# A change to a kernel

A Trainium2 kernel in Tile for eight cores. Each change is traced through the code before it is run; then its result is given, and at the end why.

## The inputs

From the reference program:

~~~python
kernel_name = 'mk_decoder_postln_d1_seqx_r8_268561'
~~~

The reference program's inputs, by name, type and shape, before any split over the cores:

~~~text
x: bfloat16 [16, 128, 256]
ctx_2048: bfloat16 [16, 128, 256]
L0_attn_Wq: bfloat16 [256, 256]
L0_attn_bq: bfloat16 [256]
L0_attn_Wk: bfloat16 [64, 256]
L0_attn_bk: bfloat16 [64]
L0_attn_Wv: bfloat16 [64, 256]
L0_attn_bv: bfloat16 [64]
L0_attn_Wo: bfloat16 [256, 256]
L0_attn_bo: bfloat16 [256]
L0_attn_q_gain: bfloat16 [16]
L0_xattn_time_decay: bfloat16 [256]
L0_xattn_time_first: bfloat16 [256]
L0_ffn_up_weight: bfloat16 [1024, 256]
L0_ffn_down_weight: bfloat16 [256, 1024]
L0_ffn_up_scale: bfloat16 [1024]
L0_ffn_down_scale: bfloat16 [256]
L0_ffn_output_scale: bfloat16 [1]
~~~

## The kernel

This version passes the check below.

~~~python
import numpy as np
import ml_dtypes
from concourse import mybir
from concourse.replica_groups import get_cc_xor_peer_info
BF = mybir.dt.bfloat16
F32 = mybir.dt.float32
ALU = mybir.AluOpType
ACTF = mybir.ActivationFunctionType
AX = mybir.AxisListType
BIG = -1.0e30
NEG = -1.0e38
BOUND_BITS = 0x41400000
def input_shard_spec():
    s = ("core_a", "core_b", "hbm")
    return {"x": (s, None, None), "ctx_2048": (s, None, None)}
def _consts():
    bf = ml_dtypes.bfloat16
    p = np.arange(128)
    inv = 1.0 / 10000.0 ** (np.arange(0, 16, 2, dtype=np.float32) / 16)
    fr = np.outer(p.astype(np.float32), inv).astype(np.float32)
    cos, sin = np.cos(fr), np.sin(fr)
    rope = np.zeros((128, 2, 20, 16), np.float32)
    rope[:, 0, :, :8] = cos[:, None]
    rope[:, 0, :, 8:] = cos[:, None]
    rope[:, 1, :, :8] = sin[:, None]
    rope[:, 1, :, 8:] = -sin[:, None]
    rope[:, :, 16:20] *= 4.0
    r = np.arange(64)
    im = np.zeros((128, 256), np.float32)
    im[:, 0:128] = np.eye(128)
    im[:, 128:192] = (p[:, None] % 64) == r[None]
    im[:, 192:256] = np.where((p[:, None] % 64) > r[None], BIG, 0.0)
    sel = np.zeros((8, 12, 128), np.float32)
    for pp in range(2):
        for gp in range(2):
            sel[pp * 4 + 2 * gp, pp * 2 + gp, 0:64] = 1.0
            sel[pp * 4 + 2 * gp + 1, pp * 2 + gp, 64:128] = 1.0
        for g in range(4):
            sel[pp * 4 + g, 4 + pp * 4 + g, :] = 1.0
    return {
        "im": im.astype(bf),
        "rope": rope.reshape(128, 640).astype(bf),
        "sel": sel.reshape(8, 1536).astype(bf),
    }
def kernel(tc, ins, outs):
    nc = tc.nc
    out = outs[0]
    cst = {k: nc.inline_tensor(v, name="c_" + k) for k, v in _consts().items()}
    V, S, G, T = nc.vector, nc.scalar, nc.gpsimd, nc.tensor
    ld, la, lg = nc.sync.dma_start, nc.scalar.dma_start, nc.gpsimd.dma_start
    inp = {k: v[:] for k, v in ins.items()}
    with tc.sbuf_pool(name="cp", bufs=1) as cp, tc.sbuf_pool(name="wk", bufs=2) as wk, \
            tc.psum_pool(name="ps", bufs=2) as ps, tc.manual_schedule():
        im = cp.tile([128, 256], BF, name="im")
        ident = im[:, 0:128]
        xt = cp.tile([128, 2, 256], BF, name="xt")
        ct = cp.tile([128, 2, 256], BF, name="ct")
        wq = cp.tile([128, 2, 256], BF, name="wq")
        wkv = cp.tile([128, 256], BF, name="wkv")
        wo = cp.tile([128, 2, 256], BF, name="wo")
        up = cp.tile([128, 8, 256], BF, name="up")
        dn = cp.tile([128, 2, 1024], BF, name="dn")
        rope = cp.tile([128, 2, 20, 16], BF, name="rope")
        sel = cp.tile([128, 12, 128], BF, name="sel")
        brow = cp.tile([128, 640], BF, name="brow")
        rows = cp.tile([4, 128], BF, name="rows")
        gain = cp.tile([128, 16], BF, name="gain")
        usb = cp.tile([128, 1024], BF, name="usb")
        dsb = cp.tile([128, 256], BF, name="dsb")
        osb = cp.tile([128, 1], BF, name="osb")
        chk = cp.tile([1, 272], BF, name="chk")
        big = cp.tile([1, 1], F32, name="big")
        tk = [cp.tile([128, 1088], BF, name=f"tk{b}") for b in range(2)]
        warm = cp.tile([128, 512], BF, name="warm")
        V.memset(warm[:], 0.0)
        V.memset(brow[:], 0.0)
        def spin(n, cols=512):
            pw = ps.tile([128, 512], F32, tag="sc", name="pw")
            for i in range(n):
                T.matmul(pw[:, 0:cols], lhsT=warm[:, 0:128], rhs=warm[:, 0:cols], start=True, stop=True)
        spin(6)
        ld(out=xt[:], in_=inp["x"].rearrange("b p d -> p b d"))
        la(out=wq[:], in_=inp["L0_attn_Wq"].rearrange("(t p) d -> p t d", p=128))
        lg(out=wkv[64:128, :], in_=inp["L0_attn_Wv"])
        ld(out=im[:], in_=cst["im"][:])
        ld(out=chk[:, 0:16], in_=inp["L0_attn_q_gain"].unsqueeze(0))
        ld(out=chk[:, 16:272], in_=inp["L0_xattn_time_first"].unsqueeze(0))
        la(out=wkv[0:64, :], in_=inp["L0_attn_Wk"])
        lg(out=brow[0:1, 256:320], in_=inp["L0_attn_bk"].unsqueeze(0))
        lg(out=brow[0:1, 320:384], in_=inp["L0_attn_bv"].unsqueeze(0))
        ld(out=brow[0:1, 0:256], in_=inp["L0_attn_bq"].unsqueeze(0))
        S.preload_act_table_set("natural_log_exp_and_others")
        ld(out=rope[:].rearrange("p a h d -> p (a h d)"), in_=cst["rope"][:])
        ld(out=gain[:], in_=inp["L0_attn_q_gain"].partition_broadcast(128))
        ld(out=wo[:], in_=inp["L0_attn_Wo"].rearrange("(t p) d -> p t d", p=128))
        ld(out=up[:], in_=inp["L0_ffn_up_weight"].rearrange("(t p) d -> p t d", p=128))
        ld(out=usb[:], in_=inp["L0_ffn_up_scale"].partition_broadcast(128))
        ld(out=dn[:], in_=inp["L0_ffn_down_weight"].rearrange("(t p) d -> p t d", p=128))
        ld(out=ct[:], in_=inp["ctx_2048"].rearrange("b p d -> p b d"))
        ld(out=dsb[:], in_=inp["L0_ffn_down_scale"].partition_broadcast(128))
        ones = cp.tile([128, 128], BF, name="ones")
        V.memset(ones[:], 1.0)
        eps = cp.tile([128, 2], F32, name="eps")
        V.memset(eps[:, 0:1], 16 * 1.1920929e-07)
        V.memset(eps[:, 1:2], 1e-5)
        nm = [cp.tile([128, 2, 128], BF, name=f"nm{b}") for b in range(2)]
        ka = [cp.tile([128, 4, 64], BF, name=f"ka{b}") for b in range(2)]
        kb = [cp.tile([128, 4, 128], BF, name=f"kb{b}") for b in range(2)]
        va = [cp.tile([128, 2, 2, 17], BF, name=f"va{b}") for b in range(2)]
        vb = [cp.tile([128, 4, 17], BF, name=f"vb{b}") for b in range(2)]
        V.memset(sel[:], 0.0)
        lg(out=sel[0:8].rearrange("p a k -> p (a k)"), in_=cst["sel"][:])
        for b in range(2):
            V.memset(nm[b][:], 0.0)
            V.memset(tk[b][:, 512:1088], 0.0)
            V.memset(kb[b][64:128, :, 0:64], 0.0)
            V.memset(va[b][:], 0.0)
            V.memset(va[b][0:64, :, 0, 16:17], 1.0)
            V.memset(va[b][64:128, :, 1, 16:17], 1.0)
            V.memset(vb[b][:, :, 16:17], 1.0)
        xT = [cp.tile([128, 2, 192], BF, name=f"xT{b}") for b in range(2)]
        wT = cp.tile([128, 2, 384], BF, name="wT")
        for b in range(2):
            pt = ps.tile([128, 2, 128], BF, tag="tp", name="pt")
            for t in range(2):
                T.transpose(pt[:, t, :], xt[:, b, t * 128:(t + 1) * 128], ident)
            V.tensor_copy(out=xT[b][:, :, 64:192], in_=pt[:])
            V.tensor_copy(out=xT[b][:, :, 0:64], in_=pt[:, :, 0:64])
        V.tensor_reduce(out=big[:], in_=chk[:], axis=AX.X, op=ALU.max, apply_absolute_value=True)
        for t in range(2):
            pt = ps.tile([128, 384], BF, tag=("sc", "st")[t], name="pt")
            for e in range(2):
                T.transpose(pt[:, e * 128:(e + 1) * 128], wq[:, e, t * 128:(t + 1) * 128], ident)
            T.transpose(pt[:, 256:384], wkv[:, t * 128:(t + 1) * 128], ident)
            S.copy(out=wT[:, t, :], in_=pt[:])
        for b in range(2):
            for c in range(2):
                V.tensor_copy(out=tk[b][:, c * 512:c * 512 + 512].rearrange("p (j x) -> p j x", x=128)[:, :, 64:128],
                              in_=im[:, 128 + c * 64:192 + c * 64].unsqueeze(1).to_broadcast([128, 4, 64]))
        for c in range(2):
            V.tensor_mul(out=rope[:, c, 0:16, :], in0=rope[:, c, 0:16, :],
                         in1=gain[:].unsqueeze(2).to_broadcast([128, 16, 16]))
        qkb = [cp.tile([128, 20, 16], BF, name=f"qkb{b}") for b in range(2)]
        pqs = []
        def project():
            pqs.clear()
            for b in range(2):
                pq = ps.tile([128, 320], F32, tag="acc", name="pq")
                T.matmul(pq[:], lhsT=xT[b][:, 0, 64:192], rhs=wT[:, 0, 0:320], start=True, stop=False)
                T.matmul(pq[:], lhsT=xT[b][:, 1, 64:192], rhs=wT[:, 1, 0:320], start=False, stop=False)
                T.matmul(pq[:], lhsT=ones[:], rhs=brow[:, 0:320], start=False, stop=True)
                pqs.append(pq)
        def project_v():
            pv = ps.tile([128, 2, 2, 64], F32, tag="st", name="pv")
            for b in range(2):
                for h, lo in enumerate((64, 0)):
                    for t in range(2):
                        T.matmul(pv[:, b, h, :], lhsT=xT[b][:, t, lo:lo + 128], rhs=wT[:, t, 320:384], start=(t == 0), stop=False)
                    T.matmul(pv[:, b, h, :], lhsT=ones[:], rhs=brow[:, 320:384], start=False, stop=True)
            pqs.append(pv)
        def head_norm(b):
            pq = pqs[b]
            sq = wk.tile([128, 320], F32, name="sq")
            ss = wk.tile([128, 20], F32, name="ss")
            rr = wk.tile([128, 20], F32, name="rr")
            t1 = wk.tile([128, 20, 16], BF, name="t1")
            t2 = wk.tile([128, 20, 16], BF, name="t2")
            (S.copy if b else V.tensor_copy)(out=qkb[b][:].rearrange("p h d -> p (h d)"), in_=pq[:])
            yield
            S.activation(out=sq[:], in_=qkb[b][:].rearrange("p h d -> p (h d)"), func=ACTF.Square)
            G.tensor_mul(out=t2[:, :, 0:8], in0=qkb[b][:, :, 8:16], in1=rope[:, 1, :, 0:8])
            G.tensor_mul(out=t2[:, :, 8:16], in0=qkb[b][:, :, 0:8], in1=rope[:, 1, :, 8:16])
            yield
            for part in range(2):
                if part == 0:
                    V.tensor_mul(out=t1[:], in0=qkb[b][:], in1=rope[:, 0])
                else:
                    V.tensor_reduce(out=ss[:], in_=sq[:].rearrange("p (h d) -> p h d", d=16), axis=AX.X, op=ALU.add)
                    S.activation(out=rr[:], in_=ss[:], func=ACTF.Ln, bias=eps[:, 0:1])
                    S.activation(out=rr[:], in_=rr[:], func=ACTF.Exp, scale=-0.5)
                yield
            V.tensor_add(out=t1[:], in0=t1[:], in1=t2[:])
            yield
            V.tensor_mul(
                out=tk[b][:, 512:1088].rearrange("p (g x) -> p g x", x=144)[:, :, 0:16],
                in0=t1[:, 16:20, :],
                in1=rr[:, 16:20].unsqueeze(2).to_broadcast([128, 4, 16]))
            yield
            V.tensor_mul(
                out=tk[b][:, 0:512].rearrange("p (j x) -> p j x", j=4)[:, :, 0:64]
                    .rearrange("p j (g d) -> p g j d", g=4),
                in0=t1[:, 0:16, :].rearrange("p (g j) d -> p g j d", g=4),
                in1=rr[:, 0:16].rearrange("p (g j) -> p g j", g=4).unsqueeze(3).to_broadcast([128, 4, 4, 16]))
            yield
        def v_copy(b):
            pv = pqs[2]
            cpy = S.copy
            cpy(out=vb[b][:, :, 0:16], in_=pv[:, b, 0].rearrange("p (g d) -> p g d", d=16))
            for i in range(2):
                cpy(out=va[b][i * 64:(i + 1) * 64, :, i, 0:16],
                    in_=pv[i * 64:(i + 1) * 64, b, 1].rearrange("p (a i d) -> p a i d", i=2, d=16)[:, :, i, :])
        qT = [cp.tile([128, 2, 4, 64], BF, name=f"qT{b}") for b in range(2)]
        def k_transpose(b):
            pk = ps.tile([128, 4, 128], BF, tag="tp", name="pk")
            for g in range(4):
                T.transpose(pk[:, g, :], tk[b][:, 512 + g * 128:640 + g * 128], ident)
            cpy = V.tensor_copy if b else S.copy
            cpy(out=ka[b][:], in_=pk[:, :, 0:64])
            cpy(out=kb[b][:, :, 64:128], in_=pk[:, :, 64:128])
            V.tensor_copy(out=kb[b][0:64, :, 0:64], in_=ka[b][0:64, :, :])
        def q_transpose(b):
            pj = ps.tile([128, 4, 128], BF, tag="tp", name="pj")
            for j in range(4):
                T.transpose(pj[:, j, :], tk[b][:, j * 128:(j + 1) * 128], ident)
            V.tensor_copy(out=qT[b][:].rearrange("p c j q -> p j c q"), in_=pj[:].rearrange("p j (c q) -> p j c q", c=2))
        def layernorm(src, dst, act):
            st = wk.tile([128, 6], F32, tag="st6", name="st")
            mv = wk.tile([128, 2], F32, tag="mv", name="mv")
            rs = wk.tile([128, 3], F32, tag="rs", name="rs")
            V.bn_stats(out=st[:], in_=src)
            V.bn_aggr(out=mv[:], in_=st[:])
            S.activation(out=rs[:, 0:1], in_=mv[:, 1:2], func=ACTF.Ln, bias=eps[:, 1:2])
            S.activation(out=rs[:, 0:1], in_=rs[:, 0:1], func=ACTF.Exp, scale=-0.5)
            yield
            if act:
                V.tensor_scalar_mul(out=rs[:, 1:2], in0=mv[:, 0:1], scalar1=-1.0)
                S.activation(out=rs[:, 2:3], in_=rs[:, 1:2], func=ACTF.Identity, scale=rs[:, 0:1])
                S.activation(out=dst, in_=src, func=ACTF.Identity, scale=rs[:, 0:1], bias=rs[:, 2:3])
            else:
                V.tensor_scalar(out=dst, in0=src, scalar1=mv[:, 0:1], scalar2=rs[:, 0:1],
                                op0=ALU.subtract, op1=ALU.mult)
        x1 = [cp.tile([128, 256], BF, name=f"x1{b}") for b in range(2)]
        woT = cp.tile([128, 2, 256], BF, name="woT")
        def attention(b):
            pa_ = ps.tile([128, 2, 4, 64], F32, tag="sc", name="pa_")
            for p in range(2):
                T.matmul(pa_[:, p], lhsT=qT[b][:, 0, 2 * p:2 * p + 2, :], rhs=ka[b][:], start=True, stop=True)
            V.tensor_reduce(out=nm[b][:, 0, 0:8].rearrange("p (a g) -> p a g", a=2), in_=pa_[:], axis=AX.X,
                            op=ALU.max, negate=True)
            yield
            pb0 = ps.tile([128, 4, 128], F32, tag="sc", name="pb0")
            T.matmul(pb0[:], lhsT=qT[b][:, 1, 0:2, :], rhs=kb[b][:], start=True, stop=True)
            V.tensor_reduce(out=nm[b][:, 1, 0:4], in_=pb0[:], axis=AX.X, op=ALU.max, negate=True)
            yield
            for part in ("sc", "st"):
                if part == "st":
                    pst = ps.tile([128, 2, 4, 64], F32, tag="st", name="pst")
                    for gp in range(2):
                        T.matmul(pst[:, gp], lhsT=ka[b][:, 2 * gp:2 * gp + 2, :], rhs=qT[b][:, 0],
                                 start=(gp == 0), stop=False)
                else:
                    pb1 = ps.tile([128, 4, 128], F32, tag="sc", name="pb1")
                    T.matmul(pb1[:], lhsT=qT[b][:, 1, 2:4, :], rhs=kb[b][:], start=True, stop=True)
                    V.tensor_reduce(out=nm[b][:, 1, 4:8], in_=pb1[:], axis=AX.X, op=ALU.max, negate=True)
                yield
            pm = ps.tile([128, 128], BF, tag="tp", name="pm")
            mt0 = wk.tile([128, 128], BF, tag="mt0", name="mt0")
            T.transpose(pm[:], nm[b][:, 0, :], ident)
            S.copy(out=mt0[:], in_=pm[:])
            psb = [ps.tile([128, 2, 4, 64], F32, tag="st", name="psb0")]
            for i in range(2):
                T.matmul(psb[0][:, i], lhsT=kb[b][:, i, :], rhs=qT[b][:, 1], start=(i == 0), stop=False)
            for gp in range(2):
                for p in range(2):
                    T.matmul(pst[:, gp, 2 * p:2 * p + 2, :], lhsT=sel[:, p * 2 + gp, :], rhs=mt0[:],
                             start=False, stop=(gp == 1 and p == 1))
            pe = wk.tile([128, 2, 4, 64], BF, tag="pea", name="pe")
            S.activation(out=pe[:], in_=pst[:], func=ACTF.Exp)
            yield
            pm = ps.tile([128, 128], BF, tag="tp", name="pm")
            mt1 = wk.tile([128, 128], BF, tag="mt1", name="mt1")
            T.transpose(pm[:], nm[b][:, 1, :], ident)
            S.copy(out=mt1[:], in_=pm[:])
            yield
            pes = []
            for gp in range(2):
                if gp:
                    psb.append(ps.tile([128, 2, 4, 64], F32, tag="st", name="psb1"))
                    for i in range(2):
                        T.matmul(psb[gp][:, i], lhsT=kb[b][:, 2 * gp + i, :], rhs=qT[b][:, 1], start=(i == 0), stop=False)
                for i in range(2):
                    for p in range(2):
                        T.matmul(psb[gp][:, i, 2 * p:2 * p + 2, :], lhsT=sel[:, 4 + p * 4 + 2 * gp + i, :], rhs=mt1[:],
                                 start=False, stop=(i == 1 and p == 1))
                pb = wk.tile([128, 2, 4, 64], BF, tag=f"peb{gp}", name="pb")
                S.activation(out=pb[:], in_=psb[gp][:], func=ACTF.Exp)
                pes.append(pb)
                yield
            yield from finish_attention(b, pe, pes)
        def finish_attention(b, pe, pes):
            po = ps.tile([128, 2, 2, 4, 17], F32, tag="acc", name="po")
            for gp in range(2):
                for p in range(2):
                    T.matmul(po[:, 0, p, 2 * gp:2 * gp + 2, :], lhsT=pe[:, gp, 2 * p:2 * p + 2, :],
                             rhs=va[b][:, gp], start=True, stop=True)
            for gp in range(2):
                for i in range(2):
                    for p in range(2):
                        T.matmul(po[:, 1, p, 2 * gp + i, :], lhsT=pes[gp][:, i, 2 * p:2 * p + 2, :],
                                 rhs=vb[b][:, 2 * gp + i, :], start=True, stop=True)
            pov = po[:].rearrange("q c p g d -> q (c p g) d")
            rec = wk.tile([128, 16], F32, name="rec")
            V.reciprocal(out=rec[:], in_=pov[:, :, 16])
            on = wk.tile([128, 2, 128], BF, name="on")
            V.tensor_mul(out=on[:].rearrange("q c (h d) -> q (c h) d", d=16), in0=pov[:, :, 0:16],
                         in1=rec[:].unsqueeze(2).to_broadcast([128, 16, 16]))
            yield
            pa = ps.tile([128, 256], F32, tag="acc", name="pa")
            T.matmul(pa[:], lhsT=ident, rhs=xt[:, b, :], start=True, stop=False)
            T.matmul(pa[:], lhsT=ones[:], rhs=brow[:, 384:640], start=False, stop=False)
            pt = ps.tile([128, 2, 128], BF, tag="tp", name="pt")
            for c in range(2):
                T.transpose(pt[:, :, c * 64:(c + 1) * 64], on[:, c, :], ident)
            oT = wk.tile([128, 2, 128], BF, name="oT")
            V.tensor_copy(out=oT[:], in_=pt[:])
            T.matmul(pa[:], lhsT=oT[:, 0, :], rhs=woT[:, 0, :], start=False, stop=False)
            T.matmul(pa[:], lhsT=oT[:, 1, :], rhs=woT[:, 1, :], start=False, stop=True)
            yield
            yield from layernorm(pa[:], x1[b][:], False)
            yield
        def bounded_attention(b):
            es = []
            for part in range(3):
                pst = ps.tile([128, 2, 4, 64], F32, tag="sc", name="pst")
                for i in range(2):
                    if part == 0:
                        T.matmul(pst[:, i], lhsT=ka[b][:, 2 * i:2 * i + 2, :], rhs=qT[b][:, 0], start=True, stop=True)
                    else:
                        T.matmul(pst[:, i], lhsT=kb[b][:, 2 * part - 2 + i, :], rhs=qT[b][:, 1], start=True, stop=True)
                pe = wk.tile([128, 2, 4, 64], BF, tag=f"fpe{part}", name="pe")
                S.activation(out=pe[:], in_=pst[:], func=ACTF.Exp)
                es.append(pe)
                yield
            yield from finish_attention(b, es[0], es[1:])
        upT = cp.tile([128, 2, 8, 128], BF, name="upT")
        dnT = cp.tile([128, 8, 256], BF, name="dnT")
        dsc = cp.tile([128, 256], BF, name="dsc")
        def prep_up():
            for t in range(2):
                for hh in range(2):
                    pt = ps.tile([128, 4, 128], BF, tag="st", name="pt")
                    for i in range(4):
                        T.transpose(pt[:, i, :], up[:, hh * 4 + i, t * 128:(t + 1) * 128], ident)
                    yield
                    sl = upT[:, t, hh * 4:hh * 4 + 4, :]
                    S.activation(out=sl, in_=pt[:], func=ACTF.Sign)
                    G.tensor_mul(out=sl, in0=sl, in1=usb[:, hh * 512:hh * 512 + 512].rearrange("p (a b) -> p a b", a=4))
                    yield
        def prep_dn():
            G.tensor_mul(out=dsc[:], in0=dsb[:], in1=osb[:].to_broadcast([128, 256]))
            for hh in range(4):
                pt = ps.tile([128, 2, 256], BF, tag="st", name="pt")
                for i in range(2):
                    for t in range(2):
                        h = hh * 2 + i
                        T.transpose(pt[:, i, t * 128:(t + 1) * 128], dn[:, t, h * 128:(h + 1) * 128], ident)
                yield
                sl = dnT[:, hh * 2:hh * 2 + 2, :]
                S.activation(out=sl, in_=pt[:], func=ACTF.Sign)
                G.tensor_mul(out=sl, in0=sl, in1=dsc[:].unsqueeze(1).to_broadcast([128, 2, 256]))
                yield
        ctT = [cp.tile([128, 2, 128], BF, name=f"ctT{b}") for b in range(2)]
        cols = cp.tile([128, 4], F32, name="cols")
        edec = cp.tile([128, 2], F32, name="edec")
        ccp = cp.tile([128, 2], F32, name="ccp")
        ccn = cp.tile([128, 2], F32, name="ccn")
        wneg = cp.tile([128, 2, 128], F32, name="wneg")
        G.memset(wneg[:], 0.0)
        wdec = cp.tile([128, 2, 130], F32, name="wdec")
        unr = cp.tile([128, 2], F32, name="unr")
        fdec = cp.tile([128, 2], F32, name="fdec")
        G.memset(wdec[:], 0.0)
        def prep_ct():
            for b in range(2):
                pt = ps.tile([128, 2, 128], BF, tag="tp", name="pt")
                for t in range(2):
                    T.transpose(pt[:, t, :], ct[:, b, t * 128:(t + 1) * 128], ident)
                V.tensor_copy(out=ctT[b][:], in_=pt[:])
        def clear():
            G.memset(every[1][:, 1:, :], 0.0)
        def prep_decay():
            pt = ps.tile([128, 4], BF, tag="tp", name="pt")
            T.transpose(pt[:], rows[:], ident[0:4, 0:4])
            S.copy(out=cols[:], in_=pt[:])
            S.activation(out=edec[:], in_=cols[:, 0:2], func=ACTF.Exp)
            G.tensor_sub(out=ccp[:], in0=edec[:], in1=cols[:, 2:4])
            G.tensor_sub(out=ccn[:], in0=cols[:, 2:4], in1=edec[:])
            for t in range(2):
                G.tensor_scalar(out=wneg[:, t, :], in0=wneg[:, t, :], scalar1=edec[:, t:t + 1], scalar2=-1.0,
                                op0=ALU.add, op1=ALU.mult)
                G.memset(wneg[:, t, 127:128], NEG)
        def bounded_decay():
            pt = ps.tile([128, 4], BF, tag="tp", name="pt")
            T.transpose(pt[:], rows[:], ident[0:4, 0:4])
            S.activation(out=edec[:], in_=pt[:, 0:2], func=ACTF.Exp)
            S.mul(out=unr[:], in_=pt[:, 2:4], mul=-1.0)
            S.activation(out=fdec[:], in_=edec[:], func=ACTF.Exp, scale=-1.0)
            for t in range(2):
                G.tensor_scalar_add(out=wdec[:, t, 1:129], in0=wdec[:, t, 1:129], scalar1=fdec[:, t:t + 1])
        wop = cp.tile([128, 2, 2, 128], BF, name="wop")
        def permute_wo():
            for e in range(2):
                for a in range(2):
                    G.tensor_copy(out=wop[:, e, :, a * 64:a * 64 + 64].rearrange("p x (g d) -> p x g d", g=4),
                                  in_=wo[:, e, :].rearrange("p (g a x d) -> p a x g d", g=4, a=2, x=2)[:, a])
        def prep_wo():
            for jj in range(2):
                pt = ps.tile([128, 256], BF, tag="st", name="pt")
                for e in range(2):
                    T.transpose(pt[:, e * 128:(e + 1) * 128], wop[:, e, jj, :], ident)
                V.tensor_copy(out=woT[:, jj, :], in_=pt[:])
        x2 = [cp.tile([128, 256], BF, name=f"x2{b}") for b in range(2)]
        z = [cp.tile([128, 257], F32, name=f"z{b}") for b in range(2)]
        ab = [cp.tile([128, 2, 258], BF, name=f"ab{b}") for b in range(2)]
        for b in range(2):
            G.memset(z[b][:, 0:1], NEG)
            G.memset(ab[b][:, :, 0:2], 0.0)
        def wkv_layer(b):
            vT = ctT[b][:].rearrange("p t s -> p (t s)")
            pt = ps.tile([128, 256], BF, tag="tp", name="pt")
            for t in range(2):
                T.transpose(pt[:, t * 128:(t + 1) * 128], x1[b][:, t * 128:(t + 1) * 128], ident)
            V.tensor_tensor_scan(out=z[b][:, 1:257], data0=pt[:], data1=wneg[:].rearrange("p t s -> p (t s)"),
                                 initial=NEG, op0=ALU.max, op1=ALU.add)
            d1 = wk.tile([128, 256], F32, name="d1")
            V.tensor_sub(out=d1[:], in0=z[b][:, 0:256], in1=pt[:])
            yield
            m1 = wk.tile([128, 2, 256], F32, name="m1")
            m2 = wk.tile([128, 2, 256], F32, name="m2")
            V.tensor_scalar_min(out=m1[:, 0, :], in0=d1[:], scalar1=0.0)
            V.tensor_scalar(out=m1[:, 1, :], in0=d1[:], scalar1=0.0, scalar2=-1.0, op0=ALU.max, op1=ALU.mult)
            ex = wk.tile([128, 2, 256], BF, name="ex")
            ey = wk.tile([128, 2, 256], BF, name="ey")
            for t in range(2):
                sl = slice(t * 128, (t + 1) * 128)
                S.activation(out=m2[:, 0, sl], in_=d1[:, sl], func=ACTF.Relu, bias=ccn[:, t:t + 1], scale=-1.0)
            S.activation(out=ex[:], in_=m1[:], func=ACTF.Exp)
            yield
            for t in range(2):
                sl = slice(t * 128, (t + 1) * 128)
                S.activation(out=m2[:, 1, sl], in_=d1[:, sl], func=ACTF.Relu, bias=ccp[:, t:t + 1])
            S.activation(out=ey[:], in_=m2[:], func=ACTF.Exp, scale=-1.0)
            ev = wk.tile([128, 256], BF, name="ev")
            ew = wk.tile([128, 256], BF, name="ew")
            V.tensor_tensor_scan(out=ab[b][:, 0, 2:258], data0=ex[:, 0, :], data1=ex[:, 1, :], initial=0.0,
                                 op0=ALU.mult, op1=ALU.add)
            V.tensor_mul(out=ev[:], in0=ex[:, 1, :], in1=vT)
            V.tensor_tensor_scan(out=ab[b][:, 1, 2:258], data0=ex[:, 0, :], data1=ev[:], initial=0.0,
                                 op0=ALU.mult, op1=ALU.add)
            G.tensor_mul(out=ew[:], in0=ey[:, 1, :], in1=vT)
            yield
            nd = wk.tile([128, 2, 256], BF, name="nd")
            rc = wk.tile([128, 256], F32, name="rc")
            rb = wk.tile([128, 256], BF, name="rb")
            V.tensor_mul(out=nd[:, 0, :], in0=ab[b][:, 0, 1:257], in1=ey[:, 0, :])
            V.tensor_add(out=nd[:, 0, :], in0=nd[:, 0, :], in1=ey[:, 1, :])
            S.activation(out=rc[:], in_=nd[:, 0, :], func=ACTF.Ln)
            S.activation(out=rb[:], in_=rc[:], func=ACTF.Exp, scale=-1.0)
            V.tensor_mul(out=nd[:, 1, :], in0=ab[b][:, 1, 1:257], in1=ey[:, 0, :])
            V.tensor_add(out=nd[:, 1, :], in0=nd[:, 1, :], in1=ew[:])
            pa = ps.tile([128, 256], F32, tag="acc", name="pa")
            T.matmul(pa[:], lhsT=ident, rhs=x1[b][:], start=True, stop=False)
            yield
            y = wk.tile([128, 256], BF, name="y")
            V.tensor_mul(out=y[:], in0=nd[:, 1, :], in1=rb[:])
            for t in range(2):
                T.matmul(pa[:, t * 128:(t + 1) * 128], lhsT=y[:, t * 128:(t + 1) * 128], rhs=ident,
                         start=False, stop=(t == 1))
            yield
            yield from layernorm(pa[:], x2[b][:], False)
            yield
        exq = [cp.tile([128, 2, 130], BF, name=f"exq{b}") for b in range(2)]
        evq = [cp.tile([128, 2, 130], BF, name=f"evq{b}") for b in range(2)]
        st2 = [cp.tile([128, 2, 2, 130], BF, name=f"st2{b}") for b in range(2)]
        for b in range(2):
            G.memset(exq[b][:], 0.0)
            G.memset(evq[b][:], 0.0)
        def bounded_wkv(b):
            pt = ps.tile([128, 2, 128], BF, tag="tp", name="pt")
            for t in range(2):
                T.transpose(pt[:, t, :], x1[b][:, t * 128:(t + 1) * 128], ident)
            ek = wk.tile([128, 2, 128], BF, tag="ek", name="ek")
            ev = wk.tile([128, 2, 128], BF, tag="evf", name="ev")
            for t in range(2):
                S.activation(out=exq[b][:, t, 1:129], in_=pt[:, t, :], func=ACTF.Exp, bias=unr[:, t:t + 1])
            S.activation(out=ek[:], in_=pt[:], func=ACTF.Exp)
            yield
            flat = wdec[:].rearrange("p t s -> p (t s)")
            V.tensor_mul(out=evq[b][:, :, 1:129], in0=exq[b][:, :, 1:129], in1=ctT[b][:])
            V.tensor_tensor_scan(out=st2[b][:, 0].rearrange("p t s -> p (t s)"), data0=flat,
                                 data1=exq[b][:].rearrange("p t s -> p (t s)"), initial=0.0, op0=ALU.mult, op1=ALU.add)
            V.tensor_mul(out=ev[:], in0=ek[:], in1=ctT[b][:])
            yield
            den = wk.tile([128, 2, 128], BF, tag="den", name="den")
            num = wk.tile([128, 2, 128], BF, tag="num", name="num")
            rc = wk.tile([128, 2, 128], F32, tag="frc", name="rc")
            rb = wk.tile([128, 2, 128], BF, tag="frb", name="rb")
            V.tensor_add(out=den[:], in0=st2[b][:, 0, :, 0:128], in1=ek[:])
            S.activation(out=rc[:], in_=den[:], func=ACTF.Ln)
            S.activation(out=rb[:], in_=rc[:], func=ACTF.Exp, scale=-1.0)
            V.tensor_tensor_scan(out=st2[b][:, 1].rearrange("p t s -> p (t s)"), data0=flat,
                                 data1=evq[b][:].rearrange("p t s -> p (t s)"), initial=0.0, op0=ALU.mult, op1=ALU.add)
            V.tensor_add(out=num[:], in0=st2[b][:, 1, :, 0:128], in1=ev[:])
            pa = ps.tile([128, 256], F32, tag="acc", name="pa")
            T.matmul(pa[:], lhsT=ident, rhs=x1[b][:], start=True, stop=False)
            yield
            y = wk.tile([128, 2, 128], BF, tag="fy", name="y")
            V.tensor_mul(out=y[:], in0=num[:], in1=rb[:])
            for t in range(2):
                T.matmul(pa[:, t * 128:(t + 1) * 128], lhsT=y[:, t, :], rhs=ident, start=False, stop=(t == 1))
            yield
            yield from layernorm(pa[:], x2[b][:], False)
            yield
        lg(out=brow[0:1, 384:640], in_=inp["L0_attn_bo"].unsqueeze(0))
        lg(out=rows[0:2, :], in_=inp["L0_xattn_time_decay"].rearrange("(a p) -> a p", p=128))
        lg(out=rows[2:4, :], in_=inp["L0_xattn_time_first"].rearrange("(a p) -> a p", p=128))
        lg(out=osb[:], in_=inp["L0_ffn_output_scale"].partition_broadcast(128))
        mine = [cp.tile([128, 256], BF, name=f"mine{b}") for b in range(2)]
        every = [cp.tile([128, 8, 256], BF, name=f"every{b}") for b in range(2)]
        def ffn_layer(b):
            pt = ps.tile([128, 2, 128], BF, tag="tp", name="pt")
            for t in range(2):
                T.transpose(pt[:, t, :], x2[b][:, t * 128:(t + 1) * 128], ident)
            xT2 = wk.tile([128, 2, 128], BF, name="xT2")
            V.tensor_copy(out=xT2[:], in_=pt[:])
            pa = ps.tile([128, 256], F32, tag="acc", name="pa")
            T.matmul(pa[:], lhsT=ident, rhs=x2[b][:], start=True, stop=False)
            yield
            hd = wk.tile([128, 8, 128], BF, name="hd")
            phs = []
            for hh in range(2):
                ph = ps.tile([128, 4, 128], F32, tag=("sc", "st")[hh], name="ph")
                for i in range(4):
                    h = hh * 4 + i
                    T.matmul(ph[:, i, :], lhsT=upT[:, 0, h, :], rhs=xT2[:, 0, :], start=True, stop=False)
                    T.matmul(ph[:, i, :], lhsT=upT[:, 1, h, :], rhs=xT2[:, 1, :], start=False, stop=True)
                phs.append(ph)
            S.activation(out=hd[:, 0:4, :], in_=phs[0][:], func=ACTF.Relu)
            yield
            V.tensor_scalar_max(out=hd[:, 4:8, :], in0=phs[1][:], scalar1=0.0)
            yield
            for h in range(8):
                T.matmul(pa[:], lhsT=hd[:, h, :], rhs=dnT[:, h, :], start=False, stop=(h == 7))
            yield
            yield from layernorm(pa[:], mine[b][:], False)
            yield
        def emit(order, attn, wkv_, decay):
            gens = {"pu": prep_up(), "pd": prep_dn()}
            for b in range(2):
                gens.update({f"hn{b}": head_norm(b), f"a{b}": attn(b), f"w{b}": wkv_(b), f"f{b}": ffn_layer(b)})
            project()
            once = {"v0": lambda: v_copy(0), "v1": lambda: v_copy(1), "k0": lambda: k_transpose(0),
                    "k1": lambda: k_transpose(1), "q0": lambda: q_transpose(0), "q1": lambda: q_transpose(1),
                    "wo": prep_wo, "wp": permute_wo, "dc": decay, "ct": prep_ct, "me": clear,
                    "pv": project_v}
            for name in order.split():
                if name[:2] in ("pu", "pd") and len(name) == 2:
                    next(gens[name], None)
                    next(gens[name], None)
                elif name in ("Pu", "Pd"):
                    next(gens[name.lower()], None)
                elif name[0] == "s":
                    spin(int(name[1:]))
                elif name in once:
                    once.pop(name)()
                else:
                    next(gens[name], None)
            assert not once and all(next(g, 0) == 0 for g in gens.values())
        flag = nc.values_load(big[:].bitcast(mybir.dt.int32), min_val=0, max_val=0x7fffffff)
        with tc.If(flag < BOUND_BITS, preferred_fallthrough_block=True) as cmp:
            emit("""
                hn0 hn1 hn0 hn1 pv hn0 hn1 v0 hn0 v1 hn0 hn1 wp Pu hn0 hn0 hn1 k0 q0 s1 hn1 hn1 Pu a0 a0 k1 q1 a0 wo ct a1 a0 a1 a1 dc
                a0 pu a1 a0 pu a0 w0 pu a1 w0 a1 w0 a1 pd w1 w0 pd w1 w0 pd w1 w0 pd w1 f0 w1 me
                f0 w1 f0 f1 f0 f1 f0 f1 f0 f1 f1 f1
            """, bounded_attention, bounded_wkv, bounded_decay)
        with cmp.Else():
            emit("""
                pv wp hn0 hn0 hn0 wo hn1 hn0 pu pu hn1 hn0 hn0 hn1 hn0 hn1 k0 q0 pu pu hn1 hn1 v0 v1 me hn1 a0 a0 k1 a0 q1 a0 a0
                a1 dc a0 a0 a0 a1 a1 ct a0 a1 a1 a0 a1 a1 a0 a1 a0 a1 w0 a1 w0 a1 w0 pd pd a1
                w0 w1 pd w0 w1 w0 w1 pd w0 f0 w1 f0 w1 f0 w1 f0 w1 f1 f0 f1 f0 f1 f1 f1 f1
            """, attention, wkv_layer, prep_decay)
        with tc.collective(replica_groups=[list(range(8))], shared_outs=[every[0][:], every[1][:]], sems=2) as cc_:
            inc = cc_.remote_dma_broadcast_einops(every[0][:], mine[0][:], remote_sem=cc_.sems[0],
                                                  repeat="R p f -> S p R f")
            cc_.wait_inc(cc_.sems[0], inc, acquire=[every[0][:]])
            for arm in tc.SwitchCoreId([mybir.EngineType.Pool], n=128):
                rank = arm.logical % 8
                base = arm.logical - rank
                if rank:
                    to = get_cc_xor_peer_info(arm.logical, rank, node_id_4=arm.node_id_4)
                    cc_.remote_dma(every[1][:, rank, :], mine[1][:], remote_sem=cc_.sems[1], pid=to.peer_pid,
                                   routing_id=to.peer_routing_id, dma_engine_mask=to.peer_dma_mask)
                else:
                    total = sum(bin(get_cc_xor_peer_info(base + r, r, node_id_4=arm.node_id_4).peer_dma_mask).count("1")
                                for r in range(1, 8))
                    cc_.wait_inc(cc_.sems[1], total, acquire=[every[1][:, 1:, :]])
        view = out[:].rearrange("(r b) p d -> b p r d", b=2)
        for h in range(2):
            (nc.sync, nc.scalar)[h].dma_start(out=view[0, :, 4 * h:4 * h + 4, :], in_=every[0][:, 4 * h:4 * h + 4, :])
        nc.sync.dma_start(out=view[1, :, 0, :], in_=mine[1][:])
        nc.sync.dma_start(out=view[1, :, 1:5, :], in_=every[1][:, 1:5, :])
        nc.scalar.dma_start(out=view[1, :, 5:8, :], in_=every[1][:, 5:8, :])
~~~

## The check

Each version is built for the chip and then run in the instruction-level simulator with its race detector on. The run must end, and the outputs must be finite and agree with the reference within bounds. A version can fail by a data race, a semaphore race, a deadlock, NaN or inf, wrong values, a read of memory that it has not written, or a refusal by the build. The simulator fills memory that was never written with NaN and refuses most reads of bytes that still belong to an earlier tile. Tile gives a tile its slot at its first write; tiles of one tag take their slots in the order in which the code first writes them, while other ready work may be reordered; a deadlock over slots is found when the kernel is built.

## Change 1, to the kernel above

~~~diff
--- before.py
+++ after.py
@@ -298,6 +298,14 @@
                     for p in range(2):
                         T.matmul(po[:, 1, p, 2 * gp + i, :], lhsT=pes[gp][:, i, 2 * p:2 * p + 2, :],
                                  rhs=vb[b][:, 2 * gp + i, :], start=True, stop=True)
+            def residual():
+                pa = ps.tile([128, 256], F32, tag="acc", name="pa")
+                T.matmul(pa[:], lhsT=ident, rhs=xt[:, b, :], start=True, stop=False)
+                T.matmul(pa[:], lhsT=ones[:], rhs=brow[:, 384:640], start=False, stop=False)
+                return pa
+            if b == 0:
+                pa = residual()
+            yield
             pov = po[:].rearrange("q c p g d -> q (c p g) d")
             rec = wk.tile([128, 16], F32, name="rec")
             V.reciprocal(out=rec[:], in_=pov[:, :, 16])
@@ -305,14 +313,14 @@
             V.tensor_mul(out=on[:].rearrange("q c (h d) -> q (c h) d", d=16), in0=pov[:, :, 0:16],
                          in1=rec[:].unsqueeze(2).to_broadcast([128, 16, 16]))
             yield
-            pa = ps.tile([128, 256], F32, tag="acc", name="pa")
-            T.matmul(pa[:], lhsT=ident, rhs=xt[:, b, :], start=True, stop=False)
-            T.matmul(pa[:], lhsT=ones[:], rhs=brow[:, 384:640], start=False, stop=False)
             pt = ps.tile([128, 2, 128], BF, tag="tp", name="pt")
             for c in range(2):
                 T.transpose(pt[:, :, c * 64:(c + 1) * 64], on[:, c, :], ident)
             oT = wk.tile([128, 2, 128], BF, name="oT")
             V.tensor_copy(out=oT[:], in_=pt[:])
+            yield
+            if b == 1:
+                pa = residual()
             T.matmul(pa[:], lhsT=oT[:, 0, :], rhs=woT[:, 0, :], start=False, stop=False)
             T.matmul(pa[:], lhsT=oT[:, 1, :], rhs=woT[:, 1, :], start=False, stop=True)
             yield
@@ -484,12 +492,15 @@
             for t in range(2):
                 S.activation(out=exq[b][:, t, 1:129], in_=pt[:, t, :], func=ACTF.Exp, bias=unr[:, t:t + 1])
             S.activation(out=ek[:], in_=pt[:], func=ACTF.Exp)
+            pa = ps.tile([128, 256], F32, tag="acc", name="pa")
+            T.matmul(pa[:], lhsT=ident, rhs=x1[b][:], start=True, stop=False)
+            G.tensor_mul(out=ev[:], in0=ek[:], in1=ctT[b][:])
             yield
             flat = wdec[:].rearrange("p t s -> p (t s)")
-            V.tensor_mul(out=evq[b][:, :, 1:129], in0=exq[b][:, :, 1:129], in1=ctT[b][:])
             V.tensor_tensor_scan(out=st2[b][:, 0].rearrange("p t s -> p (t s)"), data0=flat,
                                  data1=exq[b][:].rearrange("p t s -> p (t s)"), initial=0.0, op0=ALU.mult, op1=ALU.add)
-            V.tensor_mul(out=ev[:], in0=ek[:], in1=ctT[b][:])
+            yield
+            V.tensor_mul(out=evq[b][:, :, 1:129], in0=exq[b][:, :, 1:129], in1=ctT[b][:])
             yield
             den = wk.tile([128, 2, 128], BF, tag="den", name="den")
             num = wk.tile([128, 2, 128], BF, tag="num", name="num")
@@ -498,11 +509,10 @@
             V.tensor_add(out=den[:], in0=st2[b][:, 0, :, 0:128], in1=ek[:])
             S.activation(out=rc[:], in_=den[:], func=ACTF.Ln)
             S.activation(out=rb[:], in_=rc[:], func=ACTF.Exp, scale=-1.0)
+            yield
             V.tensor_tensor_scan(out=st2[b][:, 1].rearrange("p t s -> p (t s)"), data0=flat,
                                  data1=evq[b][:].rearrange("p t s -> p (t s)"), initial=0.0, op0=ALU.mult, op1=ALU.add)
             V.tensor_add(out=num[:], in0=st2[b][:, 1, :, 0:128], in1=ev[:])
-            pa = ps.tile([128, 256], F32, tag="acc", name="pa")
-            T.matmul(pa[:], lhsT=ident, rhs=x1[b][:], start=True, stop=False)
             yield
             y = wk.tile([128, 2, 128], BF, tag="fy", name="y")
             V.tensor_mul(out=y[:], in0=num[:], in1=rb[:])
@@ -569,14 +579,14 @@
         flag = nc.values_load(big[:].bitcast(mybir.dt.int32), min_val=0, max_val=0x7fffffff)
         with tc.If(flag < BOUND_BITS, preferred_fallthrough_block=True) as cmp:
             emit("""
-                hn0 hn1 hn0 hn1 pv hn0 hn1 v0 hn0 v1 hn0 hn1 wp Pu hn0 hn0 hn1 k0 q0 s1 hn1 hn1 Pu a0 a0 k1 q1 a0 wo ct a1 a0 a1 a1 dc
-                a0 pu a1 a0 pu a0 w0 pu a1 w0 a1 w0 a1 pd w1 w0 pd w1 w0 pd w1 w0 pd w1 f0 w1 me
-                f0 w1 f0 f1 f0 f1 f0 f1 f0 f1 f1 f1
+                hn0 hn1 hn0 hn1 pv hn0 hn1 v0 hn0 v1 hn0 hn1 wp Pu hn0 hn0 hn1 k0 q0 s1 hn1 hn1 Pu a0 a0 k1 q1 a0 wo ct a1 a0 a0 a1 a1 dc
+                a0 a1 a0 pu a0 a1 a1 pu a0 a1 w0 pu a1 w0 w0 a1 w0 pd w0 w1 w0 w1 w1 pd w0 w1 w1 pd w0 w1 f0 w1 pd f0 w1 me
+                f0 f1 f0 f1 f0 f1 f0 f1 f1 f1
             """, bounded_attention, bounded_wkv, bounded_decay)
         with cmp.Else():
             emit("""
                 pv wp hn0 hn0 hn0 wo hn1 hn0 pu pu hn1 hn0 hn0 hn1 hn0 hn1 k0 q0 pu pu hn1 hn1 v0 v1 me hn1 a0 a0 k1 a0 q1 a0 a0
-                a1 dc a0 a0 a0 a1 a1 ct a0 a1 a1 a0 a1 a1 a0 a1 a0 a1 w0 a1 w0 a1 w0 pd pd a1
+                a1 dc a0 a0 a0 a1 a1 ct a0 a0 a0 a1 a1 a0 a1 a1 a0 a1 a0 a1 a1 a1 w0 a1 w0 a1 w0 pd pd a1
                 w0 w1 pd w0 w1 w0 w1 pd w0 f0 w1 f0 w1 f0 w1 f0 w1 f1 f0 f1 f0 f1 f1 f1 f1
             """, attention, wkv_layer, prep_decay)
         with tc.collective(replica_groups=[list(range(8))], shared_outs=[every[0][:], every[1][:]], sems=2) as cc_:
~~~

### Trace

1. The hunks, in order.
 - `finish_attention`, first hunk: adds a local `residual()` that allocates `pa` (tag "acc") and issues its first two matmuls. It is called for b == 0 right after the `po` matmuls, followed by a new `yield`.
 - `finish_attention`, second hunk: removes the old `pa` block, adds a `yield` after the `oT` copy, and calls `residual()` there for b == 1.
 - `bounded_wkv`, first hunk: `pa` and its identity matmul move to the first stage, the `ev` product moves to GpSimd, the `evq` product moves behind the first scan, and one `yield` is added.
 - `bounded_wkv`, second hunk: a `yield` is added between the Exp into `rb` and the second scan, and the old `pa` block is removed.
 - `emit` strings: both orders are rewritten for the new stage counts.

2. Do the stage counts satisfy `assert not once and all(next(g, 0) == 0 ...)`? A generator parked at its last yield passes, while one parked earlier returns None and fails.
 - `bounded_attention`: three part yields, then po, normalise, oT, projection, layernorm head, and layernorm tail with the final yield. That is 9 calls.
 - Bounded order, a0: 5 in the first line ("a0 a0", "a0", "a0 a0") and 4 in the second, so 9.
 - Bounded order, a1: 3 in the first line, then 6 in the second, so 9.
 - `bounded_wkv`: exps; scan 1; evq; den and rb; scan 2; y; layernorm head; tail. That is 8 calls. The second line holds w0 eight times and w1 eight times.
 - `ffn_layer` needs 6. f0 has 2 + 4 and f1 has 6.
 - `prep_up`: Pu twice plus three pu at two steps each gives 8. `prep_dn`: four pd give 8.
 The bounded arm closes.

3. The Else arm. `attention` has yields #1 to #8, then po #9, normalise #10, oT #11, projection #12, layernorm #13 and #14.
 - a0: 5 in the first line, then 6-8, 9-11, 12, 13, 14 in the second, so 14.
 - a1: 1; 2-3; 4-5; 6-7; 8; 9-11; 12; 13; 14, so 14.
 - `wkv_layer` needs 7. w0 has 3 in line two and 4 in line three, and the w1 and f tokens of line three are unchanged. The head of the arm is unchanged.
 The assertion holds here too.

4. Can the "acc" tag, with two slots, ask for a slot whose last reader is emitted later? Under `tc.manual_schedule()` that would be a deadlock where that reader's work is queued behind the request. Bounded arm:
 - pq0 and pq1 are read for the last time in hn0#1 and hn1#1.
 - a0#4 first writes po0, then pa0. Both pq slots are already free. After `po`, pa0 takes the second slot, so both are now occupied.
 - po1 is written at a1#4. The order reads a1#1, a0#4, a0#5, a1#2, a1#3, dc, a0#6, a1#4. `V.reciprocal` and `V.tensor_mul` over `pov` are in a0#5, so po0 is released before po1 asks.
 - pa1 is written at a1#7. The order reads a0#7, pu, a0#8, a1#5, a1#6, pu, a0#9, a1#7. po1 is freed at a1#5, and pa0 has its final layernorm read at a0#9. Both are earlier, so free-list and rotating assignment both work.
 - The w0 `pa` is at w0#1, after a1#7. pa1 holds one slot and the other is free.
 - The w1 `pa` is at w1#1. pa1 ended at a1#9, which precedes "w0 pd w0 w1".
 - The f0 `pa` follows w0#8, and the f1 `pa` follows w1#8.
 No request runs ahead of its release.

5. The same tag in Else.
 - po0 and pa0 are written at a0#9, long after the head_norm copies.
 - po1 at a1#9 comes after a0#10 (po0 free) and a0#14 (pa0 free).
 - pa1 at a1#12 has a free slot.
 - `wkv_layer` allocates its `pa` in its fourth stage. w0#4 is the first token of line three, after a1#14, so pa1 is already finished.
 - w1#4 is also later, with one slot free.
 There is no cycle here.

6. Do the other PSUM tags suffer from the reorder?
 - "tp": each tile is written and consumed within one stage. `pt` in `finish_attention` is copied to `oT` before the new `yield`, and the `bounded_wkv` `pt` is read only by the exps in stage 1.
 - "sc": each `bounded_attention` tile is consumed by its Exp in the same stage. The f0 tile is consumed in f0#2.
 - "st" in Else: a0's pst and psb tiles finish by a0#8, and a1's begin at a1#4. In the bounded arm every later pu and pd token completes its pair, and phs[1] is read at f#3, with f1#2 after f0#3.
 All of these close on the printed order.

7. Is accumulation in `pa` preserved when its first matmul is issued early? `residual()` starts with `start=True, stop=False` and the later matmuls use `start=False`. The Trainium skill's page on PSUM says `first_mm` clears bits over the whole bank for the written quadrants, so another start in the same bank would lose the partial sum. PSUM tiles are padded to a bank, and po, pa, pst and pt have separate live slots. The po1 starts at a1#4 fall in po0's former bank while pa0 keeps its own. The wkv `pa` is held over several stages, and only its own y matmuls touch it. The sum survives.

8. Data dependencies.
 - `residual()` reads `xt`, `ones` and `brow[:, 384:640]`. The `brow` rows are memset, then loaded by `lg(out=brow[0:1, 384:640]...)` before `emit`.
 - w0#1 reads `x1[0]`, written at a0#9. w1#1 reads `x1[1]`, written at a1#9. The order gives both.
 - `unr`, `wdec` and `ctT` come from dc and ct, ahead of every w stage. ct stands in the first line, so the GpSimd product moved to stage 1 finds `ctT`.
 - `woT` (wo) precedes a0#7 and a1#7 in the bounded arm and a0#12 in Else. upT and dnT are complete before f0#2 and f0#4.
 - In Python, `ev` is bound before the new `G.tensor_mul`, and `pa` in `finish_attention` is bound in exactly one branch for each b.

9. Is `G.tensor_mul(out=ev[:], in0=ek[:], in1=ctT[b][:])` legal? All three operands are bf16 SBUF tiles of [128, 2, 128]. The Trainium skill bars GpSimd from PSUM, and `pt` is not an operand. Its producer is the ScalarE Exp into `ek`, and its reader is the later `V.tensor_add(out=num...)`. Both go through tracked tiles, so semaphores are inserted. Shared-port contention with VectorE costs time only.

10. `evq` is now written after scan 1. Scan 1 reads `exq` and `flat`, not `evq`. Scan 2, in stage 5, reads `evq`, written in stage 3. The pad columns come from the early `G.memset(evq[b][:], 0.0)`. The values are identical.

11. SBUF work tags with two buffers. ek, evf, fpe and on each have one tile for each b in an arm. The layernorm tiles mv and rs live over two stages (st6 ends in the first): a0#8-9, a1#8-9, w0#7-8, w1#7-8, then f0 and f1. The third request follows the first's end each time. No new SBUF tile is added.

12. Weighing. No fault was found. The riskiest new access is the early pa0 taking the second "acc" slot beside po0, with po1 still to come. It closes on `V.tensor_mul(out=on[:]...)` in a0#5, ahead of a1#4, and on a0#9 ahead of a1#7. Stage counts match in both arms and the collective part is untouched. The forecast is a pass.

Verdict before the run: it passes the check (chance of passing: 93 in 100).

### Result

The version passed the check.

## Why change 1 passed

A near version deadlocked:

~~~text
concourse.bass_interp.DeadlockException: Deadlock detected!
Tile pa_472 (needed by I-473, InstMatmult from kernel.py::302) is waiting for a slot of tag 'acc' of pool 'ps' (bufs=2); all of that tag's slots are held by pa_430, po_459.
If the tiles on a line above must be live at the same time, raise bufs= for their tag or give some of them another tag.
Core 0, ins I-474, InstMatmult from kernel.py::303 deadlocked waiting for instruction I-473, InstMatmult from kernel.py::302 to start in instruction I-474
Core 0, ins I-475, InstMatmult from kernel.py::318 deadlocked waiting for instruction I-474, InstMatmult from kernel.py::303 to start in instruction I-475
[cut]
~~~

From that version to this one:

~~~diff
--- before.py
+++ after.py
@@ -299,7 +299,11 @@
                         T.matmul(po[:, 1, p, 2 * gp + i, :], lhsT=pes[gp][:, i, 2 * p:2 * p + 2, :],
                                  rhs=vb[b][:, 2 * gp + i, :], start=True, stop=True)
-            pa = ps.tile([128, 256], F32, tag="acc", name="pa")
-            T.matmul(pa[:], lhsT=ident, rhs=xt[:, b, :], start=True, stop=False)
-            T.matmul(pa[:], lhsT=ones[:], rhs=brow[:, 384:640], start=False, stop=False)
+            def residual():
+                pa = ps.tile([128, 256], F32, tag="acc", name="pa")
+                T.matmul(pa[:], lhsT=ident, rhs=xt[:, b, :], start=True, stop=False)
+                T.matmul(pa[:], lhsT=ones[:], rhs=brow[:, 384:640], start=False, stop=False)
+                return pa
+            if b == 0:
+                pa = residual()
             yield
             pov = po[:].rearrange("q c p g d -> q (c p g) d")
@@ -316,4 +320,6 @@
             V.tensor_copy(out=oT[:], in_=pt[:])
             yield
+            if b == 1:
+                pa = residual()
             T.matmul(pa[:], lhsT=oT[:, 0, :], rhs=woT[:, 0, :], start=False, stop=False)
             T.matmul(pa[:], lhsT=oT[:, 1, :], rhs=woT[:, 1, :], start=False, stop=True)
~~~

The easiest place to break is tag "acc", `bufs=2`, in the bounded arm, where the order is a0#6, a1#4, a0#7, pu, a0#8, a1#5, a1#6, pu, a0#9, a1#7 (a1#4 is the fourth `a1` step). At a1#4, `po` of b=1 takes one slot while `pa` of b=0 still holds the other; its projection comes at a0#7 and its last layernorm read at a0#9. The line that keeps this right is `if b == 1:` with `pa = residual()` after the `oT` yield. It moves the second `pa` to a1#7, after `po` of b=1 is read at a1#5 and `pa` of b=0 at a0#9.

The near version wrote `pa` straight after `po` for both b. Three "acc" tiles were then needed at a1#4. Its message says pa_472 waits while pa_430 and po_459 hold both slots: likely b=1's `pa`, b=0's `pa` and b=1's `po`. I-474 waits behind I-473, and I-475, likely a0#7's matmul with `oT[:, 0, :]`, waits behind I-474. So the work that would free pa_430 stands behind the request. The slot count comes from the code and the message: a third live tile of a two-slot tag waits. In Else, a1#9 follows a0#14, so the same early allocation would find `pa` of b=0 finished there (not run separately).

The trace in hindsight. The forecast was right. Step 4 decided it: it placed `po` of b=1 at a1#4, `pa` of b=0 in use until a0#9, and `pa` of b=1 at a1#7, which is exactly the difference from the near version. Recounted: 9 calls for each bounded `a`, 14 in Else, 8 for each bounded `w`, 7 in Else, 6 for each `f`; all agree with the order strings. The pass settles the slot order, the stage counts, and the moved `ev` and `evq` products in the simulator; it settles nothing about the chip.

To carry over. When an allocation moves earlier in interleaved generators under `tc.manual_schedule()`, walk the order string and count the live tiles of its tag at each first write. Check that neither the releasing work nor anything it must wait for stands behind the request.
